# A change to a kernel

A Trainium2 kernel in raw Bass. Each change is traced through the code before it is run; then its result is given, and at the end why.

## The inputs

From the reference program:

~~~python
kernel_name = 'mk_early_fusion_embed_d4_tok_img256_r4_62a28f'
~~~

The reference program's inputs, by name, type and shape:

~~~text
x: float32 [4, 64, 64, 1]
x_txt: int32 [4, 512]
L0_tok_p_w: float32 [32, 3]
L0_tok_p_b: float32 [32]
L0_tok_fw: float32 [4, 2, 32, 32, 12, 12, 2]
L0_tok_w1_w: float32 [4, 32, 32]
L0_tok_w1_b: float32 [4, 32]
L0_tok_w2_w: float32 [4, 32, 32]
L0_tok_w2_b: float32 [4, 32]
L0_tok_q1_w: float32 [4, 32]
L0_tok_q1_b: float32 [4]
L0_tok_q2_w: float32 [1, 4]
L0_tok_q2_b: float32 [1]
L0_txt_turns: float32 [50257, 4]
L0_txt_poly_coeffs: float32 [4, 5, 64]
L0_attn_ln1_g: float32 [64]
L0_attn_ln1_b: float32 [64]
L0_attn_qkv_w: float32 [64, 192]
L0_attn_qkv_b: float32 [192]
L0_attn_bias_table: float32 [1023]
L0_attn_scale: float32 []
L0_attn_proj_w: float32 [64, 64]
L0_attn_proj_b: float32 [64]
L0_attn_ln2_g: float32 [64]
L0_attn_ln2_b: float32 [64]
L0_ffn_hl_w: float32 [4, 16, 64]
L0_ffn_hl_b: float32 [4, 16]
L0_ffn_wq: float32 [4, 4, 16, 16]
L0_ffn_wk: float32 [4, 16, 16]
L0_ffn_wv: float32 [4, 16, 16]
L0_ffn_gate_w: float32 [4, 4, 64]
L0_ffn_gate_b: float32 [4, 4]
L0_ffn_ln_g: float32 [16]
L0_ffn_ln_b: float32 [16]
L0_ffn_fc1_w: float32 [16, 16]
L0_ffn_fc1_b: float32 [16]
L0_ffn_fc2_w: float32 [16, 16]
L0_ffn_fc2_b: float32 [16]
L0_ffn_fnorm_g: float32 [16]
L0_ffn_fnorm_b: float32 [16]
L0_ffn_fgate_w: float32 [4, 64]
L1_attn_qkv_w: float32 [64, 192]
L1_attn_qkv_b: float32 [192]
L1_attn_proj_w: float32 [64, 64]
L1_attn_proj_b: float32 [64]
L1_attn_ln1_g: float32 [64]
L1_attn_ln1_b: float32 [64]
L1_attn_w1: float32 [64, 256]
L1_attn_b1: float32 [256]
L1_attn_w2: float32 [256, 64]
L1_attn_b2: float32 [64]
L1_attn_ln2_g: float32 [64]
L1_attn_ln2_b: float32 [64]
L1_ffn_ln1_w: float32 [64]
L1_ffn_ln2_w: float32 [64]
L1_ffn_wq: float32 [64, 64]
L1_ffn_wk: float32 [32, 64]
L1_ffn_wv: float32 [32, 64]
L1_ffn_wo: float32 [64, 64]
L1_ffn_router_w: float32 [8, 64]
L1_ffn_w1: float32 [8, 170, 64]
L1_ffn_w2: float32 [8, 64, 170]
L1_ffn_w3: float32 [8, 170, 64]
L2_attn_Wq: float32 [64, 64]
L2_attn_Wk: float32 [64, 64]
L2_attn_Wv: float32 [64, 64]
L2_attn_Wo: float32 [64, 64]
L2_ffn_Wg: float32 [64, 8]
L2_ffn_bg: float32 [8]
L2_ffn_W1: float32 [8, 64, 128]
L2_ffn_b1: float32 [8, 128]
L2_ffn_W2: float32 [8, 128, 64]
L2_ffn_b2: float32 [8, 64]
L3_attn_Wq: float32 [64, 64]
L3_attn_bq: float32 [64]
L3_attn_Wk: float32 [64, 64]
L3_attn_bk: float32 [64]
L3_attn_Wv: float32 [64, 64]
L3_attn_bv: float32 [64]
L3_ffn_gamma: float32 [64]
L3_ffn_beta: float32 [64]
L3_ffn_Wr: float32 [64, 8]
L3_ffn_br: float32 [8]
L3_ffn_W1: float32 [8, 64, 128]
L3_ffn_b1: float32 [8, 128]
L3_ffn_W2: float32 [8, 128, 64]
L3_ffn_b2: float32 [8, 64]
~~~

## The kernel

This version passes the check below. Parts that the changes do not touch are left out, as marked.

~~~python
from contextlib import ExitStack
import numpy as np
import concourse.bass as bass
from concourse import mybir
ALU = mybir.AluOpType
# ... lines 6 to 11 stand in the diff
IMG, TXT = 64, 512
C, G, KX, KY, HALF = 32, 64, 24, 12, 288
NEG = -1.0e30
HID = 170
HP = HID // 2
class Chain:
    def __init__(self, eng, sem):
        self.eng, self.sem, self.n = eng, sem, 0
    def __call__(self, ins):
        self.n += 1
        ins.then_inc(self.sem, 1)
        self.eng.wait_ge(self.sem, self.n)
def wide(ap, shape):
    return ap.to_broadcast(shape)
# ... lines 26 to 28 left out
    for _ in range(4):
# ... lines 30 to 55 left out
def halves(ap):
    return ap.rearrange("p (c n) -> p c n", c=2)
class Attention:
    def __init__(self, nc, st, name, ps, maps, dv, causal, q_of, k_of, v_of, out_of, mask=None, strip=None):
        self.ps, self.maps, self.dv, self.causal = ps, maps, dv, causal
        self.q_of, self.k_of, self.v_of, self.out_of, self.mask, self.strip = q_of, k_of, v_of, out_of, mask, strip
        sb = lambda n, shape: st.enter_context(nc.sbuf_tensor(f"{name}_{n}", shape, F32))
        self.probs = sb("probs", [Q, 2, S])
        self.probs_t = sb("probs_t", [Q, 2, T, Q])
        self.neg_max = sb("neg_max", [Q, 4])
        self.row_sum = sb("row_sum", [Q, 2, maps])
        self.inv_sum = sb("inv_sum", [Q, maps])
        self.biased = sb("biased", [Q, 2, S]) if strip is not None else None
        names = ("scores_ready", "max_ready", "probs_ready", "turned", "turned_copied", "product_ready", "out_ready")
        self.sems = [st.enter_context(nc.semaphore(f"{name}_{n}")) for n in names]
        (self.scores_ready, self.max_ready, self.probs_ready, self.turned, self.turned_copied,
         self.product_ready, self.out_ready) = self.sems
        self.units = [(t, m) for t in range(T) for m in range(maps)]
# ... lines 74 to 78 left out
    def tensor(self, pe, ident):
        n = len(self.units)
        turned = self.ps[0:Q, 4:6, :].rearrange("p b (k n) -> p (b k) n", n=128)
        for step in range(n + 2):
            if step < n:
                t, m = self.units[step]
                if step >= 2:
                    pe.wait_ge(self.probs_ready, step - 1)
                for a in range(0, self.keys(t), 512):
                    z = min(self.keys(t), a + 512)
                    mm = pe.matmul(self.scores_at(step)[:, a:z], self.q_of(m, t), self.k_of(m, a, z),
                                   start=True, stop=True)
                mm.then_inc(self.scores_ready, 1)
            if 1 <= step <= n:
                i = step - 1
                t, m = self.units[i]
                pe.wait_ge(self.probs_ready, i + 1)
                if i >= 1:
                    pe.wait_ge(self.turned_copied, i)
                for k in range(self.keys(t) // Q):
                    mm = pe.transpose(turned[:, k, 0:Q], self.probs[:, i % 2, Q * k:Q * k + Q], ident[0:Q, 0:Q])
                mm.then_inc(self.turned, 1)
            if step >= 2:
                i = step - 2
                t, m = self.units[i]
                pe.wait_ge(self.turned_copied, i + 1)
                if m == 0 and t >= 2:
                    pe.wait_ge(self.out_ready, t - 1)
                last = self.keys(t) // Q - 1
                for k in range(last + 1):
                    mm = pe.matmul(self.ps[0:Q, 6 + t % 2, m * self.dv:(m + 1) * self.dv],
                                   self.probs_t[:, i % 2, k, :], self.v_of(m, k), start=(k == 0), stop=(k == last))
                mm.then_inc(self.product_ready, 1)
    def scalar(self, act):
        for i, (t, m) in enumerate(self.units):
            act.wait_ge(self.max_ready, i + 1)
            if i >= 2:
                act.wait_ge(self.turned, i - 1)
            if m == 0 and t >= 2:
                act.wait_ge(self.out_ready, t - 1)
            src = self.scores_at(i) if self.biased is None else self.biased[:, i % 2, :]
            act.activation(self.probs[:, i % 2, 0:self.keys(t)], src[:, 0:self.keys(t)], ACT.Exp,
                           bias=self.neg_max[:, i % 4:i % 4 + 1],
                           accum_out=self.row_sum[:, t % 2, m:m + 1]).then_inc(self.probs_ready, 1)
    def vector(self, dve, link):
        n = len(self.units)
        turned = self.ps[0:Q, 4:6, :].rearrange("p b (k n) -> p (b k) n", n=128)
        for step in range(n + 2):
            if step < n:
                t, m = self.units[step]
                dve.wait_ge(self.scores_ready, step + 1)
                s = self.scores_at(step)
                if self.causal:
                    diag = s[:, Q * t:Q * t + Q]
                    link(dve.tensor_tensor(diag, diag, self.mask, ALU.add))
                if self.biased is not None:
                    if step >= 2:
                        dve.wait_ge(self.probs_ready, step - 1)
                    out = self.biased[:, step % 2, :]
                    link(dve.tensor_tensor(out, s[:, 0:S], self.strip(t), ALU.add))
                    s = out
                dve.tensor_reduce(self.neg_max[:, step % 4:step % 4 + 1], s[:, 0:self.keys(t)], AX.X, ALU.max,
                                  negate=True).then_inc(self.max_ready, 1)
            if 1 <= step <= n:
                i = step - 1
                t, m = self.units[i]
                dve.wait_ge(self.turned, i + 1)
                if i >= 2:
                    dve.wait_ge(self.product_ready, i - 1)
                k = self.keys(t) // Q
                dve.tensor_copy(self.probs_t[:, i % 2, 0:k, :], turned[:, 0:k, 0:Q]).then_inc(self.turned_copied, 1)
            if step >= 2 and self.units[step - 2][1] == self.maps - 1:
                t = self.units[step - 2][0]
                dve.wait_ge(self.product_ready, step - 1)
                if t >= 1:
                    dve.wait_ge(self.out_ready, t)
                link(dve.reciprocal(self.inv_sum[:, :], self.row_sum[:, t % 2, :]))
# ... lines 156 to 161 stand in the diff
        def sb(name, shape, dt=F32):
            return ctx.enter_context(nc.sbuf_tensor(name, shape, dt))
        ps = ctx.enter_context(nc.psum_tensor("ps", [128, 8, 512], F32))
        h_in = nc.dram_tensor("h_tokens", (B, S, D), F32, kind="Internal").ap()
        h_mid = nc.dram_tensor("h_after_attention", (B, S, D), F32, kind="Internal").ap()
        sx_all = nc.dram_tensor("head_inputs", (B, S, D), F32, kind="Internal").ap()
# ... lines 168 to 173 stand in the diff
        ones = sb("ones", [1, Q])
        att_scale = sb("att_scale", [Q, 1])
        strip = sb("strip", [Q, S + S - Q])
        rows = {}
        for n in ("l0a_g1", "l0a_b1", "l0a_g2", "l0a_b2", "l1a_g1", "l1a_b1", "l1a_g2", "l1a_b2",
                  "l1f_w1", "l1f_w2", "l3f_g", "l3f_b"):
            rows[n] = sb("row_" + n, [Q, D])
        for n in ("l0f_g", "l0f_b", "l0f_fg", "l0f_fb", "l0f_gate"):
            rows[n] = sb("row_" + n, [Q, 16])
        rows["l2f_bg"] = sb("row_l2f_bg", [Q, 8])
        rows["l3f_br"] = sb("row_l3f_br", [Q, 8])
        w = {}
# ... lines 186 to 192 stand in the diff
                         ("l1f_w1", [D, 8, HID]), ("l1f_w3", [D, 8, HID]), ("l1f_w2", [HP, 8, 2, D]),
                         ("l2a_q", [D, 64]), ("l2a_k", [D, 64]), ("l2a_v", [D, 64]), ("l2a_o", [D, 64]),
                         ("l2f_g", [D, 8]), ("l2f_w1", [D, 8, 128]), ("l2f_w2", [128, 8, D]), ("l2f_b2", [8, D]),
                         ("l3f_r", [D, 8]), ("l3f_w1", [D, 8, 128]), ("l3f_w2", [128, 8, D]), ("l3f_b2", [8, D]),
                         ("l2f_b1", [128, 8]), ("l3f_b1", [128, 8])):
            w[n] = sb("w_" + n, shape)
# ... lines 199 to 202 left out
        st = sb("st", [Q, 4, 24])
        xT = sb("xT", [D + 1, S])
        yT = sb("yT", [D + 1, S])
        resid = sb("resid", [Q, T, D])
        previous = []
        class Stage:
            def __init__(self, name):
                self.name, self.st, self.sems = name, ExitStack(), []
            def sb(self, name, shape, dt=F32):
                return self.st.enter_context(nc.sbuf_tensor(f"{self.name}_{name}", shape, dt))
            def sem(self, name):
                s = ctx.enter_context(nc.semaphore(f"{self.name}_{name}"))
                self.sems.append(s)
                return s
# ... lines 217 to 221 left out
            def __exit__(self, *e):
                self.st.__exit__(*e)
                previous[:] = self.sems
        def end_of_pass(name):
            with Stage(name) as sg:
                block = sg.block()
                @block.sync
                def _(sp):
                    clear_previous(sp, sg.sems)
# ... lines 231 to 234 left out
        def two(b, p):
            return ps[0:p, b:b + 2, 0:HALF]
        def tiles(b, width=D):
            return ps[0:Q, b, 0:T * width].rearrange("p (t n) -> p t n", t=T)
        def turn(pe, b, src, width=D):
# ... lines 240 to 242 left out
        def by_feature(pe, b, weight, src):
            for c in range(2):
                mm = pe.matmul(ps[0:weight.shape[1], b + c, 0:HALF], weight, src[:, HALF * c:HALF * c + HALF],
                               start=True, stop=True)
            return mm
        def by_token(pe, b, src, weight):
            n = weight.shape[1]
            for t in range(T):
                mm = pe.matmul(ps[0:Q, b, n * t:n * t + n], src[:, Q * t:Q * t + Q], weight, start=True, stop=True)
            return mm
        def softmax_first(dve, link, logits, st):
            p, g, n = logits.shape
            top = st[0:p, 0, 0:g]
            link(dve.tensor_reduce(top, logits, AX.X, ALU.max))
            link(dve.tensor_tensor(logits, logits, wide(top.unsqueeze(2), [p, g, n]), ALU.subtract))
        def softmax_last(dve, link, e, st):
            p, g, n = e.shape
            total = st[0:p, 0, 0:g]
            link(dve.tensor_reduce(total, e, AX.X, ALU.add))
            link(dve.reciprocal(total, total))
            link(dve.tensor_tensor(e, e, wide(total.unsqueeze(2), [p, g, n]), ALU.mult))
        def per_tile(row):
            return wide(row[:, :].unsqueeze(1), [Q, T, row.shape[1]])
        def per_head(row):
            return wide(row[:, :].unsqueeze(1), [Q, 24, 16])
        def heads(t):
            return t[:, :, :].rearrange("p t (n d) -> p (t n) d", n=4)
        def layer0_ffn(b):
# ... lines 271 to 291 stand in the diff
                    sp.dma_start(h[:, :, :], tokens(h_mid, b)).then_inc(loaded, 16)
                @block.vector
                def _(dve):
                    link = Chain(dve, vchain)
                    dve.wait_ge(loaded, 16)
                    layer_norm(dve, link, x[:, :, :], h[:, :, :], sq[:, :, :], st, 1e-5)
                    dve.sem_inc(vector_done, 1)
                    dve.wait_ge(tensor_done, 1)
# ... lines 300 to 329 stand in the diff
                    link(dve.tensor_tensor(y[:, :, :], y[:, :, :], resid[:, :, :], ALU.add))
                    layer_norm(dve, link, heads(x), heads(y), heads(sq), st, 1e-8)
# ... lines 332 to 356 stand in the diff
                    link(dve.tensor_tensor(h[:, :, :], h[:, :, :], x[:, :, :], ALU.add))
                @block.scalar
# ... lines 359 to 368 stand in the diff
                    act.wait_ge(vector_done, 17)
                    act.activation(fgate[:, :, :], fgate[:, :, :], ACT.Exp).then_inc(scalar_done, 1)
                @block.tensor
                def _(pe):
                    pe.wait_ge(vector_done, 1)
                    turn(pe, 0, x).then_inc(tensor_done, 1)
                    pe.wait_ge(vector_done, 2)
# ... lines 376 to 392 stand in the diff
                        mm = pe.transpose(ps[:, i // 4, 128 * (i % 4):128 * (i % 4) + Q], src, ident[0:Q, 0:Q])
                    mm.then_inc(tensor_done, 1)
                    pe.wait_ge(vector_done, 9)
                    for i in range(12):
                        mm = pe.matmul(ps[0:Q, 3, 8 * i:8 * i + 8], aoT[:, i, :], w["l0f_gate"][:, i % 2, :],
# ... lines 398 to 402 left out
                    by_token(pe, 2, xT, w["l0f_fc1"][:, :]).then_inc(tensor_done, 1)
# ... lines 404 to 406 left out
                    by_token(pe, 3, yT, w["l0f_fc2"][:, :]).then_inc(tensor_done, 1)
# ... lines 408 to 410 left out
                    by_token(pe, 2, xT[0:D, :], w["l0f_fgate"][:, :]).then_inc(tensor_done, 1)
        def layer1_attention():
            with Stage("l1a") as sg:
                tensor_done, vector_done, scalar_done, vchain = (
                    sg.sem(n) for n in ("tensor_step", "vector_step", "scalar_step", "vector_chain"))
                qk = sg.sb("qk", [Q, T, 2, D])
                v1 = sg.sb("v1", [Q, T, D + 1])
                qT = sg.sb("qT", [D, S])
                kT = sg.sb("kT", [D, S])
# ... lines 420 to 426 left out
                def _(sp):
                    clear_previous(sp, sg.sems)
                @block.vector
                def _(dve):
                    link = Chain(dve, vchain)
                    layer_norm(dve, link, x[:, :, :], h[:, :, :], sq[:, :, :], st, 1e-5)
                    dve.sem_inc(vector_done, 1)
                    link(dve.memset(v1[:, :, D:D + 1], 1.0))
                    dve.wait_ge(tensor_done, 1)
                    dve.tensor_copy(halves(xT[0:D, :]), two(0, D)).then_inc(vector_done, 1)
# ... lines 437 to 452 left out
                    dve.sem_inc(vector_done, 1)
# ... lines 454 to 456 left out
                    dve.tensor_copy(halves(qT[:, :]), two(0, D)).then_inc(vector_done, 1)
                    dve.wait_ge(tensor_done, 4)
                    dve.tensor_copy(halves(kT[:, :]), two(5, D)).then_inc(vector_done, 1)
                    for k, (bank, col) in enumerate(place):
                        dve.wait_ge(tensor_done, 10)
                        n = S - Q * k
                        src = ps[0:Q, bank:bank + 2, :].rearrange("p b n -> p (b n)")[:, col:col + n]
                        dve.tensor_tensor(sT[:, k, Q * k:Q * k + Q], src[:, 0:Q], keep[:, :], ALU.mult).then_inc(vchain, 1)
# ... lines 465 to 468 left out
                    dve.sem_inc(vector_done, 1)
# ... lines 470 to 500 left out
                def _(pe):
# ... lines 502 to 535 left out
                    for t in range(T):
                        dst = ps[0:Q, 6, D * t:D * t + D]
# ... lines 538 to 548 left out
        def layer1_ffn():
            with Stage("l1f") as sg:
# ... lines 551 to 560 left out
                qT = sg.sb("qT", [128, S])
                kT = sg.sb("kT", [128, S])
                ao = sg.sb("ao", [Q, T, D])
                probs = sg.sb("router_probs", [Q, T, 8])
                top = sg.sb("top", [Q, T, 8])
                index = sg.sb("index", [Q, T, 8], U32)
# ... lines 567 to 571 left out
                att = Attention(nc, sg.st, "l1f_att", ps, 4, 16, True,
# ... lines 573 to 583 left out
                def _(dve):
# ... lines 585 to 596 left out
                    first, second = v6[:, :, :, 0:8], v6[:, :, :, 8:16]
# ... lines 598 to 701 left out
        def layer2_attention():
            with Stage("l2a") as sg:
                tensor_done, vector_done, scalar_done, vchain = (
                    sg.sem(n) for n in ("tensor_step", "vector_step", "scalar_step", "vector_chain"))
                spread, spread_copied, best_ready, exp_ready, weights_ready, turned, turned_copied, product_ready = (
# ... lines 707 to 709 left out
                kT = sg.sb("kT", [D, S])
# ... lines 711 to 717 left out
                neg_max = sg.sb("neg_max", [Q, 2])
                total = sg.sb("total", [Q, T, 4])
                ao = sg.sb("ao", [Q, T, D])
# ... lines 721 to 747 left out
                def _(dve):
# ... lines 749 to 786 left out
                    prod = ps[0:Q, 7, 0:384].rearrange("p (g d) -> p g d", d=16)
# ... lines 788 to 853 left out
        def layer3_attention():
            with Stage("l3a") as sg:
                tensor_done, vector_done, scalar_done, vchain = (
                    sg.sem(n) for n in ("tensor_step", "vector_step", "scalar_step", "vector_chain"))
                qT = sg.sb("qT", [D, S])
                kT = sg.sb("kT", [D, S])
                v = sg.sb("v", [Q, T, D])
                o = sg.sb("o", [Q, T, D])
                att = Attention(nc, sg.st, "l3a_att", ps, 1, D, False,
# ... lines 863 to 899 left out
        def moe_layer(name, bias_row, router, w1, b1, w2, b2, soft):
            with Stage(name) as sg:
# ... lines 902 to 907 left out
                index = sg.sb("index", [Q, T, 8], U32)
# ... lines 909 to 917 left out
                def _(sp):
                    clear_previous(sp, sg.sems)
                @block.vector
                def _(dve):
# ... lines 922 to 926 left out
                    dve.sem_inc(vector_done, 1)
                    dve.wait_ge(tensor_done, 1)
                    dve.tensor_copy(halves(xT[0:D, :]), two(0, D)).then_inc(vector_done, 1)
# ... lines 930 to 932 left out
                    if soft:
                        link(dve.tensor_tensor(second[:, :], top[:, :, 1], top[:, :, 0], ALU.subtract))
                        dve.sem_inc(vector_done, 1)
                        dve.wait_ge(scalar_done, 1)
                        first = st[:, 0, 0:T]
# ... lines 938 to 942 left out
                    else:
                        dve.sem_inc(vector_done, 1)
                    link(dve.tensor_tensor(share[:, :, :], hot[:, 0, :, :], hot[:, 1, :, :], ALU.add))
                    dve.sem_inc(vector_done, 1)
                    for e in range(8):
                        dve.wait_ge(down_ready, e + 1)
                        wide_share = wide(share[:, :, e:e + 1], [Q, T, D])
                        if e == 0:
                            dve.tensor_tensor(acc[:, :, :], tiles(4), wide_share, ALU.mult).then_inc(added, 1)
# ... lines 952 to 956 left out
                    dve.tensor_copy(halves(shareT[:, :]), two(2, 8)).then_inc(vector_done, 1)
# ... lines 958 to 961 left out
                def _(act):
                    if soft:
                        act.wait_ge(vector_done, 3)
                        act.activation(second[:, :], second[:, :], ACT.Exp).then_inc(scalar_done, 1)
# ... lines 966 to 973 left out
                def _(pe):
# ... lines 975 to 977 left out
                    by_token(pe, 6, xT[0:D, :], router[:, :]).then_inc(tensor_done, 1)
                    def down(e):
# ... lines 980 to 982 left out
                        by_token(pe, 4 + e % 2, hidden[:, e % 2, :], w2[:, e, :]).then_inc(down_ready, 1)
# ... lines 984 to 995 left out
                    by_token(pe, 7, shareT, b2[:, :]).then_inc(tensor_done, 1)
        def row1(ap, n, p=Q):
            return wide(ap.rearrange("(a n) -> a n", a=1), [p, n])
# ... lines 999 to 1021 stand in the diff
                load(strip[:, :], a["bias_strip"])
                load(att_scale[:, :], row1(a["L0_attn_scale"], 1))
                for n, src in (("l0a_g1", "L0_attn_ln1_g"), ("l0a_b1", "L0_attn_ln1_b"), ("l0a_g2", "L0_attn_ln2_g"),
# ... lines 1025 to 1029 left out
                    load(rows[n][:, :], row1(a[src], rows[n].shape[1]))
                load(rows["l0f_gate"][:, :], row1(a["L0_ffn_gate_b"].rearrange("n e -> (n e)"), 16))
# ... lines 1032 to 1040 left out
                for j, n in enumerate("qkv"):
# ... lines 1042 to 1056 left out
                load(w["l3f_r"][:, :], a["L3_ffn_Wr"])
                for l in "23":
                    load(w[f"l{l}f_w1"][:, :, :], a[f"L{l}_ffn_W1"].rearrange("e d h -> d e h"))
# ... lines 1060 to 1071 stand in the diff
                    load(w["l0f_fc2"][r, r], a["l0_fc2T"])
                    load(w["l0f_fc1"][D:D + 1, r], a["L0_ffn_fc1_b"].rearrange("(a n) -> a n", a=1))
                    load(w["l0f_fc2"][D:D + 1, r], a["L0_ffn_fc2_b"].rearrange("(a n) -> a n", a=1))
                load(w["l0f_fgate"][:, :], a["l0_fgateT"])
                sp.wait_ge(loaded, count[0])
        fourier(nc, a, ps, ident, h_in, Stage, clear_previous, end_of_pass)
        text(nc, a, ps, ident, h_in, Stage, clear_previous)
        if upto == 0:
            return dump(nc, Stage, clear_previous, h_in, out)
        with nc.Fori(0, B) as b:
            with Stage("l0a") as sg:
                loaded = sg.sem("h_loaded")
                tensor_done = sg.sem("tensor_step")
                vector_done = sg.sem("vector_step")
                scalar_done = sg.sem("scalar_step")
                vchain = sg.sem("vector_chain")
                stored = sg.sem("stored")
                qT = sg.sb("qT", [D, S])
                kT = sg.sb("kT", [D, S])
                v = sg.sb("v", [Q, T, D])
                o = sg.sb("o", [Q, T, D])
                att = Attention(nc, sg.st, "l0a_att", ps, 1, D, False,
# ... lines 1094 to 1096 left out
                sg.sems += att.sems
                block = sg.block()
                @block.sync
                def _(sp):
                    clear_previous(sp, sg.sems)
# ... lines 1102 to 1108 left out
                def _(dve):
# ... lines 1110 to 1117 left out
                    dve.tensor_copy(halves(xT[0:D, :]), two(0, D)).then_inc(vector_done, 1)
                    dve.wait_ge(tensor_done, 3)
                    dve.tensor_copy(halves(kT[:, :]), two(4, D)).then_inc(vector_done, 1)
                    att.vector(dve, link)
                    dve.wait_ge(att.out_ready, T)
                    dve.wait_ge(tensor_done, 5)
                    dve.tensor_copy(halves(yT[0:D, :]), two(0, D)).then_inc(vector_done, 1)
# ... lines 1125 to 1130 left out
                    dve.sem_inc(vector_done, 2)
                    layer_norm(dve, link, x[:, :, :], h[:, :, :], sq[:, :, :], st, 1e-5)
                    dve.sem_inc(vector_done, 1)
                    dve.wait_ge(tensor_done, 7)
                    dve.tensor_copy(halves(xT[0:D, :]), two(4, D)).then_inc(vector_done, 1)
                    dve.wait_ge(tensor_done, 8)
                    dve.tensor_copy(y[:, :, :], tiles(6)).then_inc(vector_done, 1)
                @block.scalar
                def _(act):
                    act.wait_ge(tensor_done, 2)
                    act.copy(halves(qT[:, :]), two(2, D)).then_inc(scalar_done, 1)
                    act.wait_ge(tensor_done, 4)
                    act.activation(v[:, :, :], tiles(6), ACT.Copy, scale=att_scale[:, :]).then_inc(scalar_done, 1)
                    att.scalar(act)
                @block.tensor
                def _(pe):
# ... lines 1147 to 1149 left out
                    by_feature(pe, 2, w["l0a_qkv"][:, 0:64], xT).then_inc(tensor_done, 1)
# ... lines 1151 to 1203 left out
def dump(nc, Stage, clear_previous, src, out):
    with Stage("dump") as sg:
        done = sg.sem("done")
# ... lines 1207 to 1211 left out
def fourier(nc, a, ps, ident, h_in, Stage, clear_previous, end_of_pass):
    NX = G // 2
    with ExitStack() as keepers:
        def sb(name, shape, dt=F32):
            return keepers.enter_context(nc.sbuf_tensor("fno_" + name, shape, dt))
# ... lines 1217 to 1241 left out
        with Stage("lift") as sg:
            loaded = sg.sem("loaded")
            zeroed = sg.sem("zeroed")
# ... lines 1245 to 1287 left out
        with nc.Fori(0, 4) as layer:
            with Stage("fno") as sg:
# ... lines 1290 to 1297 left out
                def _(sp):
                    clear_previous(sp, sg.sems)
                    fw = a["L0_tok_fw"][bass.ds(layer, 1)]
                    for g in range(4):
                        hh, kh = g // 2, g % 2
                        src = fw[0:1, hh].rearrange("l i o x y c -> (l i) o (x y c)")[:, :, 144 * kh:144 * kh + 144]
# ... lines 1304 to 1314 left out
                def _(pe):
# ... lines 1316 to 1335 left out
                    for m in range(72):
                        for g in range(4):
# ... lines 1338 to 1340 left out
                            dst = ps[p, 2 * g + j // 3, col:col + 8]
# ... lines 1342 to 1409 left out
                def _(dve):
# ... lines 1411 to 1419 left out
                    for g in range(4):
                        for b in range(B):
                            for k in range(2):
                                src = ps[C * b:C * b + C, k, 0:288].rearrange("p (y c k) -> p y c k", y=6, c=2)
# ... lines 1424 to 1431 left out
                    for j3 in range(2):
                        dve.wait_ge(did["mix"], j3 + 1)
                        for g in range(4):
                            k0 = 6 * g + 3 * j3
                            for b in range(B):
                                src = ps[C * g:C * g + C, 2 * g + j3, 0:288].rearrange("p (j y c b) -> p j (y c) b", j=3, y=KY, c=2)
                                dst = mixed[:, b, :, :, k0:k0 + 3].rearrange("p y c j -> p j (y c)")
# ... lines 1439 to 1455 left out
        with Stage("img") as sg:
            turned, copied, read, acted, done, fin = (sg.sem(n) for n in
# ... lines 1458 to 1654 left out
~~~

## The check

Each version is built for the chip and then run in the instruction-level simulator with its race detector on. The run must end, and the outputs must be finite and agree with the reference within bounds. A version can fail by a data race, a semaphore race, a deadlock, NaN or inf, wrong values, a read of memory that it has not written, or a refusal by the build. The simulator fills memory that was never written with NaN and refuses most reads of bytes that still belong to an earlier tile. The race detector takes semaphore waits and drains, with what follows from them, as order. Queue order serves between TensorE's matmuls and transposes, except in the row-tile case below; on another engine it does not order a compute instruction's write after an earlier compute instruction's read, whatever the distance. It also counts as data races, when nothing orders them, two engines on one PSUM bank and 32-partition quadrant, reads included; two matmuls from different row tiles of one tiling mode into one bank and quadrant; and two Pool instructions in which different Q7 cores both read or both write the same 16 partitions, the cores being counted from each operand's start partition. A wait on an engine's compute instruction covers its earlier compute instructions. Most reads of SBUF or PSUM bytes last written under another tensor's name are refused, padding included.

## Change 1, to the kernel above

~~~diff
--- before.py
+++ after.py
@@ -6,6 +6,7 @@
 ACT = mybir.ActivationFunctionType
 AX = mybir.AxisListType
 F32 = mybir.dt.float32
+BF16 = mybir.dt.bfloat16
 I32 = mybir.dt.int32
 U32 = mybir.dt.uint32
 B, S, Q, T, D = 4, 576, 96, 6, 64
@@ -156,6 +157,190 @@
                 prod = self.ps[0:Q, 6 + t % 2, 0:self.maps * self.dv].rearrange("p (m d) -> p m d", m=self.maps)
                 dve.tensor_tensor(self.out_of(t), prod, wide(self.inv_sum[:, :].unsqueeze(2), [Q, self.maps, self.dv]),
                                   ALU.mult).then_inc(self.out_ready, 1)
+def split3(dve, link, parts, value, rest):
+    link(dve.tensor_copy(parts[0], value))
+    link(dve.tensor_tensor(rest, value, parts[0], ALU.subtract))
+    link(dve.tensor_copy(parts[1], rest))
+    link(dve.tensor_tensor(parts[2], rest, parts[1], ALU.subtract))
+class SplitAttention:
+    def __init__(self, nc, st, name, ps, groups, members, ident, mask, mask_t, v1, out_of):
+        self.ps, self.G, self.E, self.M = ps, groups, members, groups * members
+        self.ident, self.mask, self.mask_t, self.v1, self.out_of = ident, mask, mask_t, v1, out_of
+        sb = lambda n, shape, dt=F32: st.enter_context(nc.sbuf_tensor(f"{name}_{n}", shape, dt))
+        self.q_stack = sb("q_stack", [Q, T, self.M, 96], BF16)
+        self.k_stack = sb("k_stack", [Q, T, self.G, 96], BF16)
+        self.rest = sb("rest", [Q, T, self.M, 16])
+        self.qT = sb("qT", [99, self.M, S], BF16)
+        self.kT = sb("kT", [99, self.G, S], BF16)
+        self.probs_t = sb("probs_t", [Q, 2, self.E, Q])
+        self.neg_max = sb("neg_max", [Q, 2, self.M])
+        self.max_rest = sb("max_rest", [Q, self.M])
+        self.max_parts = sb("max_parts", [Q, 2, self.M, 3], BF16)
+        self.inv_sum = sb("inv_sum", [Q, self.M])
+        names = ("stacks_ready", "stack_turned", "stack_copied_v", "stack_copied_s", "scores_ready", "max_ready",
+                 "parts_ready", "parts_turned", "parts_copied", "turned_ready", "probs_ready", "product_ready", "out_ready")
+        self.sems = [st.enter_context(nc.semaphore(f"{name}_{n}")) for n in names]
+        (self.stacks_ready, self.stack_turned, self.stack_copied_v, self.stack_copied_s, self.scores_ready,
+         self.max_ready, self.parts_ready, self.parts_turned, self.parts_copied, self.turned_ready,
+         self.probs_ready, self.product_ready, self.out_ready) = self.sems
+        self.per_bank = min(8, self.M)
+        self.rounds = self.M // self.per_bank
+        self.loads = [("k", t) for t in range(T)] + [("q", t, r) for t in range(T) for r in range(self.rounds)]
+        self.steps = [(t, g, k) for t in range(T) for g in range(self.G) for k in range(t + 1)]
+    def bank16(self, b, rows, n):
+        return self.ps[rows, b, :].bitcast(BF16)[:, 0:n * Q].rearrange("p (m n) -> p m n", n=Q)
+    def stack(self, dve, link, stack, value, rest, order):
+        first = [order.index(j) for j in range(3)]
+        parts = [stack[:, :, :, 16 * f:16 * f + 16] for f in first]
+        split3(dve, link, parts, value, rest)
+        for i, j in enumerate(order):
+            if i not in first:
+                link(dve.tensor_copy(stack[:, :, :, 16 * i:16 * i + 16], parts[j]))
+    def vector_stacks(self, dve, link, q, k):
+        link(dve.memset(self.kT[96:99, :, :], 1.0))
+        self.stack(dve, link, self.k_stack, k, self.rest[:, :, 0:self.G, :], (0, 1, 0, 2, 1, 0))
+        dve.sem_inc(self.stacks_ready, 1)
+        self.stack(dve, link, self.q_stack, q, self.rest[:, :, :, :], (0, 0, 1, 0, 1, 2))
+        dve.sem_inc(self.stacks_ready, 1)
+    def copy_stacks(self, eng, copy, parity, done):
+        for i, load in enumerate(self.loads):
+            if i % 2 != parity:
+                continue
+            eng.wait_ge(self.stack_turned, i + 1)
+            t = load[1]
+            if load[0] == "k":
+                dst, n = self.kT[0:96, :, Q * t:Q * t + Q], self.G
+            else:
+                m = load[2] * self.per_bank
+                dst, n = self.qT[0:96, m:m + self.per_bank, Q * t:Q * t + Q], self.per_bank
+            copy(dst, self.bank16(i % 8, slice(0, 96), n)).then_inc(done, 1)
+    def tensor_stacks(self, pe):
+        for i, load in enumerate(self.loads):
+            if i == 0 or i == T:
+                pe.wait_ge(self.stacks_ready, 1 + (i == T))
+            if i >= 8:
+                pe.wait_ge(self.stack_copied_s if i % 2 else self.stack_copied_v, (i - 8) // 2 + 1)
+            t = load[1]
+            if load[0] == "k":
+                src, n = self.k_stack[:, t, :, :], self.G
+            else:
+                m = load[2] * self.per_bank
+                src, n = self.q_stack[:, t, m:m + self.per_bank, :], self.per_bank
+            dst = self.bank16(i % 8, slice(0, 96), n)
+            for m in range(n):
+                mm = pe.transpose(dst[:, m, :], src[:, m, :], self.ident[:, :])
+            mm.then_inc(self.stack_turned, 1)
+        pe.wait_ge(self.stack_copied_v, (len(self.loads) + 1) // 2)
+        pe.wait_ge(self.stack_copied_s, len(self.loads) // 2)
+    def tensor(self, pe):
+        self.tensor_stacks(pe)
+        M, E, G = self.M, self.E, self.G
+        def scores(t, m):
+            i = M * t + m
+            if i >= 2:
+                pe.wait_ge(self.max_ready, i - 1)
+            if t >= 1 and m < 3:
+                pe.wait_ge(self.parts_copied, self.rounds * t)
+            b, n = 2 * (i % 2), Q * (t + 1)
+            dst = self.ps[0:Q, b:b + 2, :].rearrange("p b n -> p (b n)")
+            for a in range(0, n, 512):
+                z = min(n, a + 512)
+                mm = pe.matmul(dst[:, a:z], self.qT[0:96, m, Q * t:Q * t + Q], self.kT[0:96, m // E, a:z],
+                               start=True, stop=False, skip_group_check=True)
+            cuts = [Q * t, n] if n <= 512 else [Q * t, 512, n]
+            for a, z in zip(cuts, cuts[1:]):
+                mm = pe.matmul(dst[:, a:z], self.ident[:, :], self.mask[:, a - Q * t:z - Q * t],
+                               start=False, stop=True, skip_group_check=True)
+            mm.then_inc(self.scores_ready, 1)
+        def turn_max(t):
+            pe.wait_ge(self.parts_ready, t + 1)
+            for r in range(self.rounds):
+                dst = self.bank16(2 * r, slice(96, 99), self.per_bank)
+                for m in range(self.per_bank):
+                    mm = pe.transpose(dst[:, m, :], self.max_parts[:, t % 2, self.per_bank * r + m, :], self.ident[:, :])
+                mm.then_inc(self.parts_turned, 1)
+        def turned_scores(j):
+            t, g, k = self.steps[j]
+            if j >= 2:
+                pe.wait_ge(self.probs_ready, j - 1)
+            if g == k == 0:
+                pe.wait_ge(self.parts_copied, self.rounds * (t + 1))
+            dst = self.ps[0:Q, 4 + j % 2, 0:E * Q].rearrange("p (e n) -> p e n", e=E)
+            mm = pe.matmul(dst, self.kT[:, g, Q * k:Q * k + Q], self.qT[:, E * g:E * g + E, Q * t:Q * t + Q],
+                           start=True, stop=(k < t))
+            if k == t:
+                mm = pe.matmul(dst, self.ident[:, :], wide(self.mask_t[:, :].unsqueeze(1), [Q, E, Q]),
+                               start=False, stop=True)
+            mm.then_inc(self.turned_ready, 1)
+        def product(j):
+            t, g, k = self.steps[j]
+            pe.wait_ge(self.probs_ready, j + 1)
+            if g == k == 0 and t >= 2:
+                pe.wait_ge(self.out_ready, t - 1)
+            for e in range(E):
+                m = E * g + e
+                mm = pe.matmul(self.ps[0:Q, 6 + t % 2, 17 * m:17 * m + 17], self.probs_t[:, j % 2, e, :],
+                               self.v1[:, k, g, :], start=(k == 0 and e == 0), stop=(k == t), skip_group_check=True)
+            mm.then_inc(self.product_ready, 1)
+        for m in range(M):
+            scores(0, m)
+        turn_max(0)
+        j = 0
+        for t in range(T):
+            n = G * (t + 1)
+            m = 0
+            for s in range(n):
+                if t + 1 < T:
+                    while m < M * (s + 1) // n:
+                        scores(t + 1, m)
+                        m += 1
+                turned_scores(j)
+                if s >= 1:
+                    product(j - 1)
+                j += 1
+            product(j - 1)
+            if t + 1 < T:
+                turn_max(t + 1)
+    def scalar(self, act):
+        self.copy_stacks(act, act.copy, 1, self.stack_copied_s)
+        j = 0
+        for t in range(T):
+            for r in range(self.rounds):
+                act.wait_ge(self.parts_turned, self.rounds * t + r + 1)
+                m = self.per_bank * r
+                act.copy(self.qT[96:99, m:m + self.per_bank, Q * t:Q * t + Q],
+                         self.bank16(2 * r, slice(96, 99), self.per_bank)).then_inc(self.parts_copied, 1)
+            for _ in range(self.G * (t + 1)):
+                act.wait_ge(self.turned_ready, j + 1)
+                if j >= 2:
+                    act.wait_ge(self.product_ready, j - 1)
+                act.activation(self.probs_t[:, j % 2, :, :],
+                               self.ps[0:Q, 4 + j % 2, 0:self.E * Q].rearrange("p (e n) -> p e n", e=self.E),
+                               ACT.Exp).then_inc(self.probs_ready, 1)
+                j += 1
+    def vector(self, dve, link):
+        M = self.M
+        self.copy_stacks(dve, dve.tensor_copy, 0, self.stack_copied_v)
+        def finish(t):
+            dve.wait_ge(self.product_ready, self.G * (t + 1) * (t + 2) // 2)
+            prod = self.ps[0:Q, 6 + t % 2, 0:17 * M].rearrange("p (m d) -> p m d", m=M)
+            link(dve.reciprocal(self.inv_sum[:, :], prod[:, :, 16]))
+            link(dve.tensor_tensor(self.out_of(t), prod[:, :, 0:16], wide(self.inv_sum[:, :].unsqueeze(2), [Q, M, 16]),
+                                   ALU.mult))
+            dve.sem_inc(self.out_ready, 1)
+        for t in range(T):
+            for m in range(M):
+                i = M * t + m
+                dve.wait_ge(self.scores_ready, i + 1)
+                s = self.ps[0:Q, 2 * (i % 2):2 * (i % 2) + 2, :].rearrange("p b n -> p (b n)")[:, 0:Q * (t + 1)]
+                dve.tensor_reduce(self.neg_max[:, t % 2, m:m + 1], s, AX.X, ALU.max, negate=True).then_inc(self.max_ready, 1)
+            dve.wait_ge(self.max_ready, M * (t + 1))
+            split3(dve, link, [self.max_parts[:, t % 2, :, j] for j in range(3)], self.neg_max[:, t % 2, :],
+                   self.max_rest[:, :])
+            dve.sem_inc(self.parts_ready, 1)
+            if t >= 1:
+                finish(t - 1)
+        finish(T - 1)
 def build(nc, a, out, upto=99):
     ctx = ExitStack()
     with ctx:
@@ -168,6 +353,9 @@
         ident = sb("ident", [128, 128])
         causal = sb("causal", [Q, Q])
         keep = sb("keep", [Q, Q])
+        ident16 = sb("ident16", [Q, Q], BF16)
+        mask16 = sb("mask16", [Q, Q], BF16)
+        mask16_t = sb("mask16_t", [Q, Q], BF16)
         iota8 = sb("iota8", [Q, 8])
         cos_t = sb("cos_t", [Q, T, 8])
         sin_t = sb("sin_t", [Q, T, 8])
@@ -186,7 +374,7 @@
         for n, cols in (("l0a_qkv", 192), ("l0a_proj", 64), ("l0f_hl", 64), ("l0f_fc1", 64), ("l0f_fc2", 64),
                         ("l1a_qkv", 192), ("l1a_proj", 64), ("l1a_w1", 256), ("l3a_qkv", 192)):
             w[n] = sb("w_" + n, [D + 1, cols])
-        for n, shape in (("l0f_q", [D, 4, 128]), ("l0f_k", [D, 128]), ("l0f_v", [D, 64]),
+        for n, shape in (("l0f_qkv", [D, 384]),
                          ("l0f_gate", [128, 2, 8]), ("l0f_fgate", [D, 4]),
                          ("l1a_w2", [128, 2, 64]), ("l1a_b2", [1, 64]),
                          ("l1f_qkv", [D, 128]), ("l1f_wo", [D, 64]), ("l1f_router", [D, 8]),
@@ -271,21 +459,18 @@
             with Stage("l0f") as sg:
                 loaded, tensor_done, vector_done, scalar_done, vchain = (
                     sg.sem(n) for n in ("h_loaded", "tensor_step", "vector_step", "scalar_step", "vector_chain"))
-                qT = sg.sb("qT", [128, 4, S])
-                kT = sg.sb("kT", [128, S])
-                v = sg.sb("v", [Q, T, D])
+                qk = sg.sb("qk", [Q, T, 20, 16])
+                v1 = sg.sb("v1", [Q, T, 4, 17])
                 live = sg.sb("live", [Q, T, D])
                 ao = sg.sb("ao", [Q, T, 16, 16])
                 aoT = sg.sb("aoT", [128, 12, Q])
                 gate = sg.sb("gate", [Q, 24, 4])
                 fgate = sg.sb("fgate", [Q, T, 4])
-                att = Attention(nc, sg.st, "l0f_att", ps, 16, 16, True,
-                                lambda m, t: qT[32 * (m // 4):32 * (m // 4) + 16, m % 4, Q * t:Q * t + Q],
-                                lambda m, s, e: kT[32 * (m // 4):32 * (m // 4) + 16, s:e],
-                                lambda m, k: v[:, k, 16 * (m // 4):16 * (m // 4) + 16], lambda t: ao[:, t, :, :],
-                                mask=causal[:, :])
+                att = SplitAttention(nc, sg.st, "l0f_att", ps, 4, 4, ident16, mask16, mask16_t, v1,
+                                     lambda t: ao[:, t, :, :])
                 sg.sems += att.sems
                 block = sg.block()
+                qkv_ps = ps[0:Q, 0:6, 0:384]
                 @block.sync
                 def _(sp):
                     clear_previous(sp, sg.sems)
@@ -300,30 +485,30 @@
                     dve.tensor_copy(halves(xT[0:D, :]), two(0, D)).then_inc(vector_done, 1)
                     dve.wait_ge(tensor_done, 2)
                     dve.tensor_copy(halves(yT[0:D, :]), two(2, D)).then_inc(vector_done, 1)
+                    link(dve.memset(v1[:, :, :, 16], 1.0))
                     dve.wait_ge(tensor_done, 4)
-                    dve.tensor_scalar(halves(qT[:, 0, :]), two(0, 128), 4.0, None, ALU.mult).then_inc(vector_done, 1)
-                    dve.wait_ge(tensor_done, 6)
-                    dve.tensor_copy(halves(kT[:, :]), two(6, 128)).then_inc(vector_done, 1)
-                    dve.wait_ge(tensor_done, 8)
-                    dve.tensor_scalar(halves(qT[:, 3, :]), two(2, 128), 4.0, None, ALU.mult).then_inc(vector_done, 1)
-                    dve.wait_ge(tensor_done, 9)
-                    dve.tensor_copy(v[:, :, :], tiles(5)).then_inc(vector_done, 1)
+                    link(dve.tensor_scalar(qk[:, :, 0:16, :].rearrange("p t m d -> p t (m d)"), qkv_ps[:, :, 0:256],
+                                           4.0, None, ALU.mult))
+                    link(dve.tensor_copy(qk[:, :, 16:20, :].rearrange("p t m d -> p t (m d)"), qkv_ps[:, :, 256:320]))
+                    link(dve.tensor_copy(v1[:, :, :, 0:16], qkv_ps[:, :, 320:384].rearrange("p t (n d) -> p t n d", n=4)))
                     dve.wait_ge(scalar_done, 1)
                     link(dve.tensor_scalar(live[:, :, :], y[:, :, :], 0.0, None, ALU.not_equal))
+                    dve.sem_inc(vector_done, 4)
+                    att.vector_stacks(dve, link, qk[:, :, 0:16, :], qk[:, :, 16:20, :])
                     att.vector(dve, link)
                     dve.wait_ge(att.out_ready, T)
                     four = ao[:, :, :, :].rearrange("p t (n e) d -> p (t n) e d", n=4)
                     link(dve.tensor_tensor(four, four, wide(heads(live).unsqueeze(2), [Q, 24, 4, 16]), ALU.mult))
                     dve.sem_inc(vector_done, 1)
-                    dve.wait_ge(tensor_done, 10)
+                    dve.wait_ge(tensor_done, 5)
                     turned = ps[:, 0:3, :].rearrange("p b (k n) -> p (b k) n", n=128)[:, :, 0:Q]
                     dve.tensor_copy(aoT[:, :, :], turned).then_inc(vector_done, 1)
-                    dve.wait_ge(tensor_done, 11)
+                    dve.wait_ge(tensor_done, 6)
                     g3 = gate[:, :, :].rearrange("p (t n) e -> p t (n e)", t=T)
                     link(dve.tensor_tensor(g3, tiles(3, 16), per_tile(rows["l0f_gate"]), ALU.add))
                     softmax_first(dve, link, gate[:, :, :], st)
                     dve.sem_inc(vector_done, 1)
-                    dve.wait_ge(scalar_done, 4)
+                    dve.wait_ge(scalar_done, 2)
                     softmax_last(dve, link, gate[:, :, :], st)
                     link(dve.tensor_tensor(four, four, wide(gate[:, :, :].unsqueeze(3), [Q, 24, 4, 16]), ALU.mult))
                     link(dve.tensor_reduce(heads(y), four.rearrange("p g e d -> p g d e"), AX.X, ALU.add))
@@ -332,25 +517,25 @@
                     affine(dve, link, heads(x), per_head(rows["l0f_g"]), per_head(rows["l0f_b"]))
                     dve.sem_inc(vector_done, 1)
                     link(dve.tensor_scalar(live[:, :, :], x[:, :, :], 0.0, None, ALU.not_equal))
-                    dve.wait_ge(tensor_done, 12)
+                    dve.wait_ge(tensor_done, 7)
                     dve.tensor_copy(halves(xT[0:D, :]), two(0, D)).then_inc(vector_done, 1)
-                    dve.wait_ge(tensor_done, 13)
+                    dve.wait_ge(tensor_done, 8)
                     dve.scalar_tensor_tensor(y[:, :, :], tiles(2), 0.0, live[:, :, :], ALU.max, ALU.mult).then_inc(vector_done, 1)
-                    dve.wait_ge(tensor_done, 14)
+                    dve.wait_ge(tensor_done, 9)
                     dve.tensor_copy(halves(yT[0:D, :]), two(0, D)).then_inc(vector_done, 1)
-                    dve.wait_ge(tensor_done, 15)
+                    dve.wait_ge(tensor_done, 10)
                     link(dve.tensor_tensor(y[:, :, :], tiles(3), live[:, :, :], ALU.mult))
                     link(dve.tensor_tensor(y[:, :, :], y[:, :, :], x[:, :, :], ALU.add))
                     layer_norm(dve, link, heads(x), heads(y), heads(sq), st, 1e-8)
                     affine(dve, link, heads(x), per_head(rows["l0f_fg"]), per_head(rows["l0f_fb"]))
                     dve.sem_inc(vector_done, 1)
-                    dve.wait_ge(tensor_done, 16)
+                    dve.wait_ge(tensor_done, 11)
                     dve.tensor_copy(halves(xT[0:D, :]), two(0, D)).then_inc(vector_done, 1)
-                    dve.wait_ge(tensor_done, 17)
+                    dve.wait_ge(tensor_done, 12)
                     link(dve.tensor_copy(fgate[:, :, :], tiles(2, 4)))
                     softmax_first(dve, link, fgate[:, :, :], st)
                     dve.sem_inc(vector_done, 1)
-                    dve.wait_ge(scalar_done, 5)
+                    dve.wait_ge(scalar_done, 3)
                     softmax_last(dve, link, fgate[:, :, :], st)
                     fg = fgate[:, :, :].rearrange("p t n -> p (t n)")
                     link(dve.tensor_tensor(heads(x), heads(x), wide(fg.unsqueeze(2), [Q, 24, 16]), ALU.mult))
@@ -359,10 +544,6 @@
                 def _(act):
                     act.wait_ge(tensor_done, 3)
                     act.copy(y[:, :, :], tiles(4)).then_inc(scalar_done, 1)
-                    act.wait_ge(tensor_done, 5)
-                    act.mul(halves(qT[:, 1, :]), two(2, 128), 4.0).then_inc(scalar_done, 1)
-                    act.wait_ge(tensor_done, 7)
-                    act.mul(halves(qT[:, 2, :]), two(0, 128), 4.0).then_inc(scalar_done, 1)
                     att.scalar(act)
                     act.wait_ge(vector_done, 10)
                     act.activation(gate[:, :, :], gate[:, :, :], ACT.Exp).then_inc(scalar_done, 1)
@@ -376,17 +557,12 @@
                     by_feature(pe, 2, w["l0f_hl"][:, :], xT).then_inc(tensor_done, 1)
                     by_token(pe, 4, xT, w["l0f_hl"][:, :]).then_inc(tensor_done, 1)
                     pe.wait_ge(vector_done, 3)
-                    by_feature(pe, 0, w["l0f_q"][:, 0, :], yT[0:D, :]).then_inc(tensor_done, 1)
-                    by_feature(pe, 2, w["l0f_q"][:, 1, :], yT[0:D, :]).then_inc(tensor_done, 1)
-                    by_feature(pe, 6, w["l0f_k"][:, :], yT[0:D, :]).then_inc(tensor_done, 1)
-                    pe.wait_ge(vector_done, 4)
-                    by_feature(pe, 0, w["l0f_q"][:, 2, :], yT[0:D, :]).then_inc(tensor_done, 1)
-                    pe.wait_ge(scalar_done, 2)
-                    by_feature(pe, 2, w["l0f_q"][:, 3, :], yT[0:D, :]).then_inc(tensor_done, 1)
-                    by_token(pe, 5, yT[0:D, :], w["l0f_v"][:, :]).then_inc(tensor_done, 1)
+                    pe.wait_ge(scalar_done, 1)
+                    for t in range(T):
+                        mm = pe.matmul(ps[0:Q, t, 0:384], yT[0:D, Q * t:Q * t + Q], w["l0f_qkv"][:, :], start=True, stop=True)
+                    mm.then_inc(tensor_done, 1)
                     pe.wait_ge(vector_done, 7)
-                    pe.wait_ge(scalar_done, 3)
-                    att.tensor(pe, ident)
+                    att.tensor(pe)
                     pe.wait_ge(vector_done, 8)
                     for i in range(12):
                         src = ao[:, i // 2, 8 * (i % 2):8 * (i % 2) + 8, :].rearrange("p m d -> p (m d)")
@@ -999,23 +1175,27 @@
         with Stage("load") as sg:
             loaded = sg.sem("loaded")
             zeroed = sg.sem("zeroed")
+            tables_loaded = sg.sem("tables_loaded")
             block = sg.block()
             count = [0]
             @block.vector
             def _(dve):
-                for n in ("l0f_q", "l0f_k", "l0f_v", "l0f_gate", "l0f_fc1", "l0f_fc2"):
+                for n in ("l0f_qkv", "l0f_gate", "l0f_fc1", "l0f_fc2"):
                     dve.memset(w[n][:], 0.0).then_inc(zeroed, 1)
                 dve.memset(ones[:, :], 1.0).then_inc(zeroed, 1)
                 dve.memset(xT[D:D + 1, :], 1.0).then_inc(zeroed, 1)
                 dve.memset(yT[D:D + 1, :], 1.0).then_inc(zeroed, 1)
+                dve.wait_ge(tables_loaded, 48)
+                dve.tensor_copy(ident16[:, :], ident[0:Q, 0:Q])
+                dve.tensor_copy(mask16[:, :], causal[:, :])
+                dve.tensor_scalar(mask16_t[:, :], keep[:, :], -1.0, -NEG, ALU.add, ALU.mult)
             @block.sync
             def _(sp):
                 def load(dst, src):
                     sp.dma_start(dst, src).then_inc(loaded, 16)
                     count[0] += 16
-                load(ident[:, :], a["c_ident"])
-                load(causal[:, :], a["c_causal"])
-                load(keep[:, :], a["c_keep"])
+                for dst, src in ((ident, "c_ident"), (causal, "c_causal"), (keep, "c_keep")):
+                    sp.dma_start(dst[:, :], a[src]).then_inc(tables_loaded, 16)
                 load(iota8[:, :], a["c_iota8"])
                 load(cos_t[:, :, :], a["c_cos"])
                 load(sin_t[:, :, :], a["c_sin"])
@@ -1060,12 +1240,12 @@
                     load(w[f"l{l}f_w2"][:, :, :], a[f"L{l}_ffn_W2"].rearrange("e h d -> h e d"))
                     load(w[f"l{l}f_b2"][:, :], a[f"L{l}_ffn_b2"])
                     load(w[f"l{l}f_b1"][:, :], a[f"l{l}_b1T"])
-                sp.wait_ge(zeroed, 9)
+                sp.wait_ge(zeroed, 7)
                 for n in range(4):
                     r = slice(16 * n, 16 * n + 16)
-                    load(w["l0f_q"][r, :, 32 * n:32 * n + 16], a["l0_wqT"][n])
-                    load(w["l0f_k"][r, 32 * n:32 * n + 16], a["l0_wkT"][n])
-                    load(w["l0f_v"][r, r], a["l0_wvT"][n])
+                    load(w["l0f_qkv"][r, 64 * n:64 * n + 64], a["l0_wqT"][n].rearrange("d e o -> d (e o)"))
+                    load(w["l0f_qkv"][r, 256 + 16 * n:272 + 16 * n], a["l0_wkT"][n])
+                    load(w["l0f_qkv"][r, 320 + 16 * n:336 + 16 * n], a["l0_wvT"][n])
                     load(w["l0f_gate"][64 * (n % 2):64 * (n % 2) + 64, n // 2, 4 * (n % 2):4 * (n % 2) + 4],
                          a["l0_gateT"][n])
                     load(w["l0f_fc1"][r, r], a["l0_fc1T"])
~~~

### Trace

1. The hunks in order.
 - `BF16` is added.
 - `split3` and `SplitAttention` are added: bf16 stacks, `qT`/`kT` of 99 rows, 13 semaphores, PSUM banks 0-7.
 - `ident16`, `mask16`, `mask16_t` are added as SBUF tensors.
 - `l0f_q/k/v` become `l0f_qkv` [64,384].
 - In `layer0_ffn`, `qk` and `v1` replace `qT/kT/v`, and the `tensor_done` and `scalar_done` constants are renumbered.
 - The vector, scalar and tensor programs of that stage are rewritten.
 - In the load stage, `tables_loaded` is new, `zeroed` goes from 9 to 7, and the weight slices change.

2. Load stage. Four names plus `ones`, `xT`, `yT` give 7 increments, and `sp.wait_ge(zeroed, 7)` agrees. Three DMAs give 48, the full sum, before VectorE reads `ident`, `causal` and `keep`. The last three VectorE writes carry no increment: are they ordered before TensorE reads `ident16` in `l0f`? They lie in an earlier block, with several stages between. `self.st.__exit__(*e)` is printed, but the body of `block` is in unprinted lines. The stage's SBUF reuse and semaphore clears already need an ordered exit, so nothing printed shows a race; some risk remains. `mask16_t` is (keep-1)*1e30, that is 0 or -1e30, finite.

3. Weights. Columns 64n..64n+63 hold q of group n as (e o), 256+16n holds k, 320+16n holds v. Thus m = 4n+e, and `m // E` gives the group, as the removed `m // 4` did. The zeroed off-diagonal blocks are filled under the same name.

4. Stage counters. `vector_done`: 1 after the norm, 2 `xT`, 3 `yT`, then `sem_inc(vector_done, 4)` gives 7, replacing four separate increments. After that come 8 `ao`, 9 `aoT`, 10 gate, 11 to 17, matching the kept waits 8, 9, 10, 17. `tensor_done`: 3 before, 4 for qkv; old 10..17 become 5..12. `scalar_done`: 1, gate 2, fgate 3. All agree.

5. QKV banks. Matmuls write banks 0-5, rows 0-95, 384 fp32 each (1536 bytes). Banks 0-1 and 2-3 were read by VectorE, closed by `vector_done, 3`. Bank 4 was read by ScalarE, and the new `pe.wait_ge(scalar_done, 1)` closes it. VectorE's three reads are linked before 7, and TensorE waits for 7 before the stacks.

6. Stacks. Order (0,0,1,0,1,2) has first indices 0,2,5; (0,1,0,2,1,0) has 0,1,3. The pairs are q0k0, q0k1, q1k0, q0k2, q1k1, q2k0, the six leading terms. The sixth slice of each is written, so all 96 columns exist. `rest` serves k, then q, behind `link`. `stacks_ready` rises after chained writes, the `kT[96:99]` memset included.

7. Stack transposes. There are 6+12 = 18 loads. i=8 rewrites bank 0 and waits `stack_copied_v` >= 1, load 0; i=9 waits `stack_copied_s` >= 1; i=17 waits s >= 5, loads 1,3,5,7,9. Totals 9 and 9 match the final waits. Is a 2-byte transpose safe in layout? Each run is 96 elements, starting at 192m bytes: even length and word aligned, the condition the Trainium skill's PSUM page gives for elements landing at their own address. Eight runs are 1536 bytes. Engines only read these bf16 views, which is legal. Deadlock does not arise: k loads need only the first `stacks_ready`, and VectorE finishes q before copying.

8. Scores. Unit i uses banks 0-1 or 2-3; i >= 2 waits `max_ready` >= i-1, which is unit i-2. For t=0 the mask covers 0:96. For t=5, pieces are 0:512 and 512:576, and mask pieces 480:512 and 512:576 take `mask` columns 0:32 and 32:96. Each mask matmul adds where the first one set bits. No output crosses a bank.

9. Can `turn_max` collide? It writes rows 96-98 of banks 0 and 2 while VectorE reduces rows 0-95 of the same banks. Those rows are quadrant 3 against quadrants 0-2, and the PSUM page states that different quadrants of one bank run clean and that bit clearing is per bank and quadrant. ScalarE reads the same quadrant only after `parts_turned`. The next `turn_max` follows a `parts_copied` wait of rounds*(t+1) in `turned_scores`. `max_parts[:, t % 2]` is rewritten at t only after scores of t, issued behind `turn_max(t - 1)`; closed.

10. Transposed scores. All 99 rows are read: 0-95 from the copies, 96-98 of `kT` are 1.0, and of `qT` the three parts of the negated maximum, waited by `parts_copied`. Bank 4+j%2 waits `probs_ready` >= j-1 and `probs_t` waits `product_ready` >= j-1; both name step j-2. With k == t the identity adds `mask_t`, key on partitions. `keep` is applied in `l1a` to the diagonal block `sT[:, k, Q * k:...]`, whose columns begin at query Qk, so the orientation agrees. Exp sees at most about 0.

11. Product. `start=(k == 0 and e == 0)` clears the bank for each g. Does that destroy earlier groups? Only bits are cleared, and g is outside k, so group g-1 is finished; its data stay. For e=1..3 at k=0 bits are clear and the write overwrites; k >= 1 adds. 17*16 = 272 columns fit. Column 16 sums probabilities because `v1[..., 16]` is memset.

12. Deadlock trial. In loop t TensorE issues scores of t+1, which need VectorE past `finish(t - 1)`. Its count G*t*(t+1)/2 is reached at the end of loop t-1, before `turn_max(t)`. VectorE raises `parts_ready` before `finish`. At t=0 there is no finish. At t=5 no further scores are issued, and `finish(5)` waits 84, the total number of steps. The bank of t-2 is rewritten after `out_ready` >= t-1, raised by `finish(t - 2)`. Six `out_ready` increments match T.

13. Build rules. Row starts are 0 and 96; operands have at most three free dimensions; VectorE takes one PSUM input per instruction; each matmul's two operands share a dtype. bf16 outputs come from copies and subtractions, not sums. Stage memory grows by about 43 KiB; a complete sum cannot be formed from printed lines, but the printed persistent tensors are modest.

14. Forecast. No certain fault appears. The riskiest new access is `turn_max` in banks shared with live reductions, closed by the quadrant split and `parts_copied`. The residue is the unincremented `ident16` writes and the checks on grouped accumulation. A pass is the likelier result.

Verdict before the run: it passes the check (chance of passing: 77 in 100).

### Result

The version passed the check.

## Why change 1 passed

A near version failed with a data race:

~~~text
PsumBankConflict: PSUM bank conflict (core 0): Activation READ(ps) and the earlier DVE READ(ps) both use PSUM bank 0, partitions 0-31, and nothing orders them: the earlier instruction is DVE instruction #946 and engine Activation is only synchronized with DVE instructions through #945.
[cut]
~~~

From that version to this one:

~~~diff
--- before.py
+++ after.py
@@ -487,12 +487,12 @@
                     dve.tensor_copy(halves(yT[0:D, :]), two(2, D)).then_inc(vector_done, 1)
                     link(dve.memset(v1[:, :, :, 16], 1.0))
-                    dve.sem_inc(vector_done, 1)
                     dve.wait_ge(tensor_done, 4)
                     link(dve.tensor_scalar(qk[:, :, 0:16, :].rearrange("p t m d -> p t (m d)"), qkv_ps[:, :, 0:256],
                                            4.0, None, ALU.mult))
                     link(dve.tensor_copy(qk[:, :, 16:20, :].rearrange("p t m d -> p t (m d)"), qkv_ps[:, :, 256:320]))
-                    dve.wait_ge(scalar_done, 2)
+                    link(dve.tensor_copy(v1[:, :, :, 0:16], qkv_ps[:, :, 320:384].rearrange("p t (n d) -> p t n d", n=4)))
+                    dve.wait_ge(scalar_done, 1)
                     link(dve.tensor_scalar(live[:, :, :], y[:, :, :], 0.0, None, ALU.not_equal))
-                    dve.sem_inc(vector_done, 3)
+                    dve.sem_inc(vector_done, 4)
                     att.vector_stacks(dve, link, qk[:, :, 0:16, :], qk[:, :, 16:20, :])
                     att.vector(dve, link)
@@ -509,5 +509,5 @@
                     softmax_first(dve, link, gate[:, :, :], st)
                     dve.sem_inc(vector_done, 1)
-                    dve.wait_ge(scalar_done, 3)
+                    dve.wait_ge(scalar_done, 2)
                     softmax_last(dve, link, gate[:, :, :], st)
                     link(dve.tensor_tensor(four, four, wide(gate[:, :, :].unsqueeze(3), [Q, 24, 4, 16]), ALU.mult))
@@ -536,5 +536,5 @@
                     softmax_first(dve, link, fgate[:, :, :], st)
                     dve.sem_inc(vector_done, 1)
-                    dve.wait_ge(scalar_done, 4)
+                    dve.wait_ge(scalar_done, 3)
                     softmax_last(dve, link, fgate[:, :, :], st)
                     fg = fgate[:, :, :].rearrange("p t n -> p (t n)")
@@ -545,8 +545,4 @@
                     act.wait_ge(tensor_done, 3)
                     act.copy(y[:, :, :], tiles(4)).then_inc(scalar_done, 1)
-                    act.wait_ge(tensor_done, 4)
-                    act.wait_ge(vector_done, 4)
-                    act.copy(v1[:, :, :, 0:16], qkv_ps[:, :, 320:384].rearrange("p t (n d) -> p t n d", n=4))\
-                       .then_inc(scalar_done, 1)
                     att.scalar(act)
                     act.wait_ge(vector_done, 10)
~~~

The near version broke at the drain of `qkv_ps`, which spans PSUM banks 0-5. In the near version both ScalarE and VectorE read it once `tensor_done` reached 4. ScalarE's other wait, `act.wait_ge(vector_done, 4)`, ordered it after none of those reads, because VectorE's `dve.sem_inc(vector_done, 1)` stood after the `memset` and ahead of its own `qkv_ps` reads. That fits the message: Activation synchronized through #945, bank 0 also read by DVE instruction #946. That #946 is the `tensor_scalar` into `qk`, and the Activation read the copy into `v1`, is likely; the message names only `ps`.

The deciding rule is in the message and the PSUM page of the Trainium skill: two engines on one bank and 32-partition quadrant conflict even when both only read and touch disjoint columns.

Here `link(dve.tensor_copy(v1[:, :, :, 0:16], qkv_ps[:, :, 320:384]...` makes it VectorE's third chained read, so one engine drains the six banks. ScalarE's next PSUM read waits on `stack_turned`. Those transposes follow `pe.wait_ge(vector_done, 7)`, which `dve.sem_inc(vector_done, 4)` satisfies only after the three reads. ScalarE's earlier read of bank 4 is closed by `pe.wait_ge(scalar_done, 1)` before the matmuls.

The trace in hindsight. The forecast was right. Step 5 decided it: "VectorE's three reads are linked before 7". It did not spell out that ScalarE has no concurrent read of those banks, and step 14 ranked `turn_max` as the riskiest access instead. Step 13 is false in "about 43 KiB": the printed stage tensors add 65,056 bytes per partition and remove 22,480, a growth of 42,576 bytes, about 41.6 KiB. It is also false that bf16 outputs come only from copies and subtractions: `mask16_t` comes from an `ALU.add` and an `ALU.mult`, and `self.kT[96:99, :, :]` from a `memset`. Step 9 is false in "while VectorE reduces rows 0-95 of the same banks", and step 14 in "live reductions": `turn_max(t)` waits for `parts_ready`, raised after every reduction of t, and the scores of t+1 follow it on TensorE behind a `parts_copied` wait, so the semaphores close that access without the quadrant split. Step 2 rested on the left-out body of `block`, and step 10 inferred the orientation of `keep` from `l1a`. The pass settles for the simulator the `ident16` ordering, the mask orientation, the space and the checks on grouped accumulation. A run on a chip is not run.

To carry over. When a change lets a second engine share the draining of a PSUM tile, check that where both engines read one bank and quadrant a wait, direct or through another engine, orders one engine's reads after the other's, and does not merely cover an instruction issued before them, since two reads of one bank and quadrant also conflict.
